# A change to a kernel

A Trainium2 kernel in Tile for eight cores. Each change is traced through the code before it is run; then its result is given, and at the end why.

## The inputs

From the reference program:

~~~python
kernel_name = 'mk_xattn_ffn_d2_seqx_r4_952b55'
~~~

The reference program's inputs, by name, type and shape, before any split over the cores:

~~~text
x: bfloat16 [8, 256, 256]
ctx_1024: bfloat16 [8, 256, 256]
L0_ffn_w_gate: bfloat16 [768, 256]
L0_ffn_w_up: bfloat16 [768, 256]
L0_ffn_w_down: bfloat16 [256, 768]
L1_xattn_Wq: bfloat16 [256, 256]
L1_xattn_bq: bfloat16 [256]
L1_xattn_Wk: bfloat16 [256, 256]
L1_xattn_bk: bfloat16 [256]
L1_xattn_Wv: bfloat16 [256, 256]
L1_xattn_bv: bfloat16 [256]
L1_xattn_Wo: bfloat16 [256, 256]
L1_xattn_bo: bfloat16 [256]
L1_ffn_W1: bfloat16 [8, 256, 512]
L1_ffn_b1: bfloat16 [8, 512]
L1_ffn_W2: bfloat16 [8, 512, 256]
L1_ffn_b2: bfloat16 [8, 256]
L1_ffn_Wr: bfloat16 [256, 8]
L1_ffn_br: bfloat16 [8]
~~~

## The kernel

This version passes the check below. Parts that the changes do not touch are left out, as marked.

~~~python
from concourse import mybir
import numpy as np
import ml_dtypes
BF = mybir.dt.bfloat16
F = mybir.dt.float32
I16 = mybir.dt.int16
I32 = mybir.dt.int32
U16 = mybir.dt.uint16
ALU = mybir.AluOpType
AX = mybir.AxisListType
ACT = mybir.ActivationFunctionType
CORES = ("core_a", "core_b", "hbm")
QMAX = 32767.0
NEG = -1.0e30
BOUND2 = 57600.0
def input_shard_spec():
    return {
        "x": (CORES, None, None),
        "ctx_1024": (CORES, None, None),
        "L0_ffn_w_gate": (CORES, None),
        "L0_ffn_w_up": (CORES, None),
        "L0_ffn_w_down": (CORES, None),
    }
def _mask():
    m = np.full((32, 32), NEG, np.float32)
    for s in range(2):
        for q in range(16):
            for k in range(q + 1):
                m[s * 16 + q, s * 16 + k] = 0.0
    return np.tile(m, (4, 8)).astype(ml_dtypes.bfloat16)
def _consts(nc):
    ident = nc.inline_tensor(np.eye(128, dtype=np.float32).astype(ml_dtypes.bfloat16), name="c_ident")
    identf = nc.inline_tensor(np.eye(128, dtype=np.float32), name="c_identf")
    mask = nc.inline_tensor(_mask(), name="c_mask")
    sel = np.zeros((2, 2, 128), np.float32)
    sel[0, 0] = 1
    sel[1, 1] = 1
    sel = nc.inline_tensor(sel, name="c_sel")
    blk = nc.inline_tensor(np.repeat(np.eye(4, dtype=np.float32), 32, axis=0).astype(ml_dtypes.bfloat16), name="c_blk")
    desc = nc.inline_tensor(np.tile(np.arange(8, 0, -1, dtype=np.float32), (128, 2)), name="c_desc")
    return ident, identf, mask, sel, desc, blk
def kernel(tc, ins, outs):
    nc = tc.nc
    out = outs[0]
    mm = nc.tensor.matmul
    V = nc.vector
    A = nc.scalar
    P = nc.gpsimd
    x, ctx = ins["x"], ins["ctx_1024"]
    c_ident, c_identf, c_mask, c_sel, c_desc, c_blk = _consts(nc)
    E = mybir.EngineType
# ... lines 52 to 57 left out
    ):
        def sb(shape, dt, name):
            return sp.tile(shape, dt, name=name)
        def ps2(dt=F):
            return pp2.tile([128, 2, 512 if dt is F else 1024], dt, name="w2b", tag="w2b")
        def ps1(dt=F):
            return pp1.tile([128, 512 if dt is F else 1024], dt, name="w1b", tag="w1b")
        xt = sb([128, 2, 256], BF, "xt")
        ct = sb([128, 2, 272], BF, "ct")
        ident = sb([128, 128], BF, "ident")
# ... lines 68 to 70 left out
        identf = sb([128, 128], F, "identf")
        sel = sb([2, 2, 128], F, "sel")
        desc = sb([128, 2, 8], F, "desc")
        blk = sb([128, 4], BF, "blk")
# ... lines 75 to 80 left out
        b1 = sb([32, 128], BF, "b1")
        b2 = sb([8, 256], BF, "b2")
        w1 = sb([128, 8, 2, 512], BF, "w1")
        w2 = sb([128, 8, 4, 256], BF, "w2")
        ones = sb([128, 512], BF, "ones")
        mhalf = sb([128, 2, 1], F, "mhalf")
        xn0 = sb([128, 2, 272], BF, "xn0")
# ... lines 88 to 98 left out
        V.memset(gst[:], 0.0)
        def load(eng, dst, src):
            eng.dma_start(out=dst, in_=src)
        S = nc.sync
# ... lines 103 to 105 left out
        load(A, wraw[:, 0], ins["L0_ffn_w_up"][:, :])
        load(S, wraw[:, 1], ins["L0_ffn_w_gate"][:, :])
        load(S, wraw[0:96, 2], ins["L0_ffn_w_down"].rearrange("o (q c) -> q o c", q=3))
        load(S, mask[:], c_mask[:])
        for i in range(4):
            base = (i % 2) * 128 + (i // 2) * 64
            load(S, vA[:, :, i, 0:16], ctx[0, base : base + 64, :].rearrange("(g s) (h d) -> (s h) g d", s=8, d=16))
        for n, nm in enumerate(("Wq", "Wk", "Wv", "Wo")):
            load(S, wx[:, n], ins["L1_xattn_" + nm].rearrange("(t p) c -> p t c", p=128))
        load(S, identf[:], c_identf[:])
        load(S, sel[:], c_sel[:])
        load(S, blk[:], c_blk[:])
        for n, nm in enumerate(("bq", "bk")):
            load(S, bst[:, n], ins["L1_xattn_" + nm].rearrange("(o c) -> o c", o=1))
        for n, nm in enumerate(("bv", "bo")):
            load(S, bvo[:, n], ins["L1_xattn_" + nm].rearrange("(o c) -> o c", o=1))
        load(S, desc[:].rearrange("p a b -> p (a b)"), c_desc[:])
        load(S, wr[:], ins["L1_ffn_Wr"].rearrange("(k p) e -> p k e", p=128))
        load(S, br[:], ins["L1_ffn_br"].rearrange("(o c) -> o c", o=1))
        load(S, b1[:], ins["L1_ffn_b1"].rearrange("e (k f) -> (e k) f", f=128))
        load(S, b2[:], ins["L1_ffn_b2"][:, :])
        for h in range(2):
            load(S, w1[:, 4 * h : 4 * h + 4].rearrange("p e k f -> p (e k) f"), ins["L1_ffn_W1"][4 * h : 4 * h + 4].rearrange("e (k p) f -> p (e k) f", p=128))
            load(S, w2[:, 4 * h : 4 * h + 4].rearrange("p e k f -> p (e k) f"), ins["L1_ffn_W2"][4 * h : 4 * h + 4].rearrange("e (k p) f -> p (e k) f", p=128))
        gu_all = sb([128, 4, 8, 96], BF, "gu_all")
        dn_all = sb([128, 6, 8, 32], BF, "dn_all")
        evs = [sb([2, 8, 1], F, f"ev{r}") for r in range(4)]
# ... lines 133 to 137 left out
        ) as cc:
            def bcast(dst, src, sem, pat):
                cc.remote_dma_broadcast_einops(dst, src, remote_sem=cc.sems[sem], repeat=pat)
                cc.wait_inc(cc.sems[sem], 16, acquire=[dst])
            def warm(n):
                w = ps1()
                for _ in range(n):
                    mm(w[:, 0:256], lhsT=ident[:], rhs=ones[:, 0:256], start=True, stop=True)
            def stats(src, tag):
                st = sb([128, 2, 6], F, "st" + tag)
                mv = sb([128, 2, 2], F, "mv" + tag)
                rs = sb([128, 2, 1], F, "rs" + tag)
                for t in range(2):
                    V.bn_stats(st[:, t], src[:, t])
                for t in range(2):
                    V.bn_aggr(mv[:, t], st[:, t])
                V.tensor_scalar(rs[:], mv[:, :, 1:2], 1e-5, None, ALU.add)
                P.tensor_tensor(rs[:], rs[:], mhalf[:], ALU.pow)
                return mv, rs
            def head_transpose(src, dst, engs):
                w = ps2()
                wv = w[:].rearrange("p b (h s) -> p (b h) s", s=64)
                for h in range(16):
                    for i in range(4):
                        mm(
                            wv[32 * i : 32 * i + 32, h],
                            lhsT=src[:, i % 2, 16 * h : 16 * h + 32],
                            rhs=ident[:, 64 * (i // 2) : 64 * (i // 2) + 64],
                            start=True, stop=True, tile_position=(0, 32 * i),
                        )
                for b, eng in enumerate(engs):
                    o = dst[:, :, 8 * b : 8 * b + 8].rearrange("p s h -> p h s")
                    if eng is V:
                        V.tensor_copy(o, wv[:, 8 * b : 8 * b + 8])
                    else:
                        A.copy(o, wv[:, 8 * b : 8 * b + 8])
            def transpose_tok(src, w):
                for k in range(2):
                    for t in range(2):
                        nc.tensor.transpose(w[:, 256 * k + 128 * t : 256 * k + 128 * t + 128], src[:, t, 128 * k : 128 * k + 128], ident[:])
            kT = sb([128, 64, 16], BF, "kT")
            qT = sb([128, 64, 16], BF, "qT")
            cT = sb([128, 2, 256], BF, "cT")
            head_transpose(ct, kT, (A, A))
            w = ps1(BF)
            transpose_tok(ct, w)
            A.copy(cT[:].rearrange("p k s -> p (k s)"), w[:, 0:512])
            mv0, rs0 = stats(xt[:], "0")
            wv3 = wraw[:].rearrange("p m (b k) -> p (m b) k", k=32)
            am = sb([96, 24], F, "am")
            V.tensor_reduce(am[:], wv3, AX.X, ALU.max, apply_absolute_value=True)
            for t in range(2):
                V.tensor_scalar(xn0[:, t, 0:256], xt[:, t], mv0[:, t, 0:1], rs0[:, t], ALU.subtract, ALU.mult)
            ws = sb([96, 24], F, "ws")
            V.tensor_scalar(ws[:], am[:], 1.0 / 7.0, 1e-12, ALU.mult, ALU.max)
            wri = sb([96, 24], F, "wri")
            V.reciprocal(wri[:], ws[:])
            wq = sb([96, 24, 32], F, "wq")
            P.tensor_tensor(wq[:], wv3, wri[:].unsqueeze(2).to_broadcast([96, 24, 32]), ALU.mult)
            P.memset(wqT[:], 0.0)
            head_transpose(xn0, qT, (V, A))
            PT = sb([128, 4, 8, 32], BF, "PT")
            nmx = sb([128, 4, 8], BF, "nmx")
            pe = sb([128, 4, 8, 32], BF, "pe")
            sps = [ps1() for _ in range(4)]
            wi = sb([96, 24, 32], I16, "wi")
            wc = sb([96, 24, 32], F, "wc")
            wd = sb([96, 24, 32], BF, "wd")
            def scores(i):
                s = sps[i]
                for j in range(4):
                    mm(
                        s[32 * j : 32 * j + 32, 0:256],
                        lhsT=ident[32 * i : 32 * i + 32, 32 * i : 32 * i + 32],
                        rhs=mask[32 * i : 32 * i + 32, :],
                        start=True, stop=False, tile_position=(32 * i, 32 * j), skip_group_check=True,
                    )
                for g in range(8):
                    for j in range(4):
                        cols = slice(g * 8 + 2 * j, g * 8 + 2 * j + 2)
                        mm(
                            s[32 * j : 32 * j + 32, 32 * g : 32 * g + 32],
                            lhsT=qT[32 * i : 32 * i + 16, cols, :].rearrange("p s h -> p (s h)"),
                            rhs=kT[32 * i : 32 * i + 16, cols, :].rearrange("p s h -> p (s h)"),
                            start=False, stop=False, tile_position=(32 * i, 32 * j), skip_group_check=True,
                        )
                V.tensor_reduce(nmx[:, i], s[:, 0:256].rearrange("p (g k) -> p g k", k=32), AX.X, ALU.max, negate=True)
            def soft(i):
                s = sps[i]
                mm(
                    s[:, 0:256].rearrange("p (g k) -> p g k", k=32), lhsT=ident[:],
                    rhs=nmx[:, i].unsqueeze(2).to_broadcast([128, 8, 32]), start=False, stop=True, skip_group_check=True,
                )
                A.activation(pe[:, i].rearrange("p g k -> p (g k)"), s[:, 0:256], ACT.Exp, scale=0.25)
            def ptrans(i):
                V.transpose(PT[:, i].rearrange("p g k -> p (g k)"), pe[:, i].rearrange("p g k -> p (g k)"))
            def av(i):
                for g in range(8):
                    for j in range(4):
                        mm(
                            ops[j // 2][32 * i : 32 * i + 32, j % 2, 32 * g : 32 * g + 32],
                            lhsT=vA[32 * j : 32 * j + 32, g, i, :],
                            rhs=PT[32 * j : 32 * j + 32, i, g, :],
                            start=True, stop=True, tile_position=(32 * j, 32 * i),
                        )
# ... lines 243 to 263 left out
            wT = sb([128, 3, 2, 96], BF, "wT")
            wTp = ps1(BF)
            for m in range(3):
                for k in range(2):
                    nc.tensor.transpose(wTp[:, (2 * m + k) * 96 : (2 * m + k) * 96 + 96], wdv[:, m, k], ident[0:96, 0:96])
            oT = sb([128, 16, 8, 4, 2], BF, "oT")
            for j in range(4):
                src = ops[j // 2][:, j % 2, 0:256].rearrange("p (g s q) -> p g s q", g=8, s=2)
                dst = oT[:, :, :, j, :].rearrange("p q g s -> p g s q")
                if j % 2:
                    A.copy(dst, src)
                else:
                    V.tensor_copy(dst, src)
            A.copy(wT[:].rearrange("p m k i -> p (m k i)"), wTp[:, 0:576])
            bcast(gu_all[:], wT[:, 0:2].rearrange("p m k i -> p (m k) i"), 0, "R p k i -> S p k R i")
            bcast(dn_all[:], wT[:, 2].rearrange("p k (q o) -> p (k q) o", q=3), 1, "R p k i -> S p k R i")
# ... lines 280 to 299 left out
            b1T = sb([128, 32], F, "b1T")
            KT = sb([128, 4, 256], BF, "KT")
            bcol = sb([128, 2, 4], F, "bcol")
            bvT = sb([128, 2], BF, "bvT")
            bob = sb([128, 256], F, "bob")
            k2m = sb([4, 1], F, "k2m")
            def prep_w(n):
                w = ps1(BF)
                transpose_tok(wx[:, n], w)
                if n < 2:
                    A.copy(wqT[:, n, :, :, 0:16], w[:, 0:512].rearrange("p (k h d) -> p k h d", k=2, d=16))
                else:
                    A.copy(wvoT[:, n - 2], w[:, 0:512].rearrange("p (k c) -> p k c", k=2))
            def prep_bias():
                w = ps1()
                for n in range(2):
                    for hg in range(4):
                        mm(w[:, 4 * n + hg : 4 * n + hg + 1], lhsT=bqk[:, n, 4 * hg : 4 * hg + 4].rearrange("p h d -> p (h d)"), rhs=ones[0:1, 0:1], start=True, stop=True)
                for k in range(2):
                    mm(w[:, 8 + k : 9 + k], lhsT=bvo[0:1, 0, 128 * k : 128 * k + 128], rhs=ones[0:1, 0:1], start=True, stop=True)
                A.copy(bcol[:].rearrange("p n g -> p (n g)"), w[:, 0:8])
                A.copy(bvT[:], w[:, 8:10])
            def proj(dst_ps, n, src, hg):
                o = dst_ps[:, 256 * (hg % 2) : 256 * (hg % 2) + 256]
                for k in range(2):
                    mm(o, lhsT=wqT[:, n, k, 4 * hg : 4 * hg + 4].rearrange("p h d -> p (h d)"), rhs=src[:, k], start=(k == 0), stop=(k == 1))
                return o
            def prep_kv():
                for hp in range(2):
                    w = ps1()
                    o = [proj(w, 1, cT, hg) for hg in (2 * hp, 2 * hp + 1)]
                    for b in range(2):
                        hg = 2 * hp + b
                        A.activation(KT[:, hg], o[b], ACT.Identity, bias=bcol[:, 1, hg : hg + 1])
                w = ps1()
                for t in range(2):
                    for k in range(2):
                        mm(w[:, 256 * t : 256 * t + 256], lhsT=cT[:, k, 128 * t : 128 * t + 128], rhs=wvoT[:, 0, k], start=(k == 0), stop=(k == 1))
                A.copy(V1[:, :, :, 0:16], w[:].rearrange("p (t h d) -> p t h d", t=2, d=16))
            def prep_o():
                prep_w(3)
                w = ps1(BF)
                nc.tensor.transpose(w[:, 0:32], b1[:], ident[0:32, 0:32])
                A.copy(b1T[:], w[:, 0:32])
                w = ps1()
                mm(w[:, 0:256], lhsT=ones[0:1, 0:128], rhs=bvo[:, 1], start=True, stop=False)
                for k in range(2):
                    mm(w[:, 0:256], lhsT=bvT[:, k : k + 1].to_broadcast([128, 128]), rhs=wvoT[:, 1, k], start=False, stop=(k == 1))
                A.copy(bob[:], w[:, 0:256])
            def norm2(src, dst, tag):
                sq = sb([128, 4, 256], BF, "sq" + tag)
                V.tensor_tensor(sq[:], src[:], src[:], ALU.mult)
                w = ps2()
                for b in range(2):
                    mm(w[0:4, b], lhsT=blk[:], rhs=sq[:, 2 * b : 2 * b + 2].rearrange("p g s -> p (g s)"), start=True, stop=True)
                V.tensor_reduce(dst[:], w[0:4].rearrange("p b f -> p (b f)"), AX.X, ALU.max)
            prep_bias()
            prep_w(1)
            prep_w(2)
            prep_w(0)
            prep_kv()
            def send_max(loc, n, r):
                tp = ps2()
                nc.tensor.transpose(tp[0:n, 0, 0:128], loc[:], identf[:])
                V.tensor_reduce(gst[0:n, r : r + 1], tp[0:n, 0, 0:128], AX.X, ALU.max)
                bcast(evs[r][:], gst[:, r : r + 1], 2 + r, "R p f -> S p R f")
            def recv_max(n, r, floor):
                gp = ps2()
                for f in range(n):
                    mm(gp[:, 0, 8 * f : 8 * f + 8], lhsT=sel[:, f], rhs=evs[r][:].rearrange("p r f -> p (r f)"), start=True, stop=True)
                u = sb([128, n], F, f"gu{r}")
                inv = sb([128, n], F, f"gi{r}")
                junk = sb([128, 8 * n], F, f"gj{r}")
                for f in reversed(range(n)):
                    V.tensor_scalar(junk[:, 8 * f : 8 * f + 8], gp[:, 0, 8 * f : 8 * f + 8], 1.0 / QMAX, floor, ALU.mult, ALU.max, accum_out=u[:, f : f + 1])
                V.reciprocal(inv[:], u[:])
                return u, inv
            def floor_over(s, tag):
                f = sb([128, 1], F, "fl" + tag)
                V.reciprocal(f[:], s)
                V.tensor_scalar(f[:], f[:], 1e-12, None, ALU.mult)
                return f[:]
# ... lines 382 to 385 left out
            am1 = sb([128, 2], F, "am1")
            V.tensor_reduce(am1[:], yc[:], AX.X, ALU.max, apply_absolute_value=True)
            lm = sb([128, 1], F, "lm0")
            lj = sb([128, 2], F, "lj0")
            V.tensor_tensor_reduce(lj[:], am1[:], rs1[:].rearrange("p t o -> p (t o)"), 1.0, 0.0, ALU.mult, ALU.max, accum_out=lm[:])
            send_max(lm, 1, 0)
            xn1 = sb([128, 2, 256], F, "xn1")
            for t in range(2):
                V.tensor_scalar(xn1[:, t], yc[:, t], rs1[:, t], None, ALU.mult)
            xp = ps1()
            for t in range(2):
                for k in range(2):
                    nc.tensor.transpose(xp[:, 256 * k + 128 * t : 256 * k + 128 * t + 128], xn1[:, t, 128 * k : 128 * k + 128], identf[:])
            norm2(KT, k2m, "k")
            prep_o()
            s1, i1 = recv_max(1, 0, 1e-12)
            xi = sb([128, 2, 256], I16, "xi")
            xq = sb([128, 2, 256], BF, "xq")
            V.tensor_scalar(xi[:, 0], xp[:, 0:256], i1[:], None, ALU.mult)
            A.activation(xi[:, 1], xp[:, 256:512], ACT.Copy, scale=i1[:])
            for k in range(2):
                V.tensor_copy(xq[:, k], xi[:, k])
            fl2 = floor_over(s1[:], "2")
            guv = gu_all[:].rearrange("p (m k) r i -> p m k (r i)", m=2)
            p01 = [[ps1(), ps1()] for _ in range(2)]
            p2 = ps2()
            def piece(m, p):
                return p01[p][m][:] if p < 2 else p2[:, m]
            lp = sb([128, 2, 3], F, "lp")
            for p in range(3):
                for m in range(2):
                    for c in (2 * p, 2 * p + 1):
                        for k in range(2):
                            mm(piece(m, p)[:, 256 * (c % 2) : 256 * (c % 2) + 256], lhsT=guv[:, m, k, 128 * c : 128 * c + 128], rhs=xq[:, k], start=(k == 0), stop=(k == 1))
                    if p < 2:
                        V.tensor_reduce(lp[:, m, p : p + 1], piece(m, p), AX.X, ALU.max, apply_absolute_value=True)
            for m in range(2):
                V.tensor_reduce(lp[:, m, 2:3], piece(m, 2), AX.X, ALU.max, apply_absolute_value=True)
            lg = sb([128, 2], F, "lg")
            V.tensor_reduce(lg[:], lp[:], AX.X, ALU.max)
            send_max(lg, 2, 1)
            u2, i2 = recv_max(2, 1, fl2)
            nu = sb([128, 3, 512], I16, "nu")
            ng = sb([128, 3, 512], I16, "ng")
            th = sb([128, 3, 512], F, "th")
# ... lines 431 to 456 left out
            for p in range(3):
                if p == 1:
                    A.activation(nf[:, p], ff[:, p], ACT.Copy, scale=i3[:])
                else:
                    V.tensor_scalar(nf[:, p], ff[:, p], i3[:], None, ALU.mult)
                V.tensor_tensor(ff[:, p], nf[:, p], nu[:, p], ALU.mult)
                V.tensor_reduce(l4[:, p : p + 1], ff[:, p], AX.X, ALU.max, apply_absolute_value=True)
            l4m = sb([128, 1], F, "l4m")
            V.tensor_reduce(l4m[:], l4[:], AX.X, ALU.max)
            warm(16)
            send_max(l4m, 1, 3)
            r4 = sb([128, 1], F, "r4")
            V.scalar_tensor_tensor(r4[:], u3[:], r3[:], s2[:, 0:1], ALU.mult, ALU.mult)
            fl4 = floor_over(r4[:], "4")
            warm(12)
            u4, i4 = recv_max(1, 3, fl4)
            no = sb([128, 3, 512], I16, "no")
            nob = sb([128, 6, 256], BF, "nob")
            V.tensor_scalar(no[:, 0], ff[:, 0], i4[:], None, ALU.mult)
            A.activation(no[:, 1], ff[:, 1], ACT.Copy, scale=i4[:])
            V.tensor_copy(nob[:, 0:2], no[:, 0].rearrange("p (c s) -> p c s", c=2))
            V.tensor_scalar(no[:, 2], ff[:, 2], i4[:], None, ALU.mult)
            V.tensor_copy(nob[:, 2:4], no[:, 1].rearrange("p (c s) -> p c s", c=2))
            V.tensor_copy(nob[:, 4:6], no[:, 2].rearrange("p (c s) -> p c s", c=2))
# ... lines 481 to 490 left out
            warm(16)
            xn2 = sb([128, 2, 256], BF, "xn2")
            mv2, rs2 = stats(x2[:], "2")
            x2b = sb([128, 2, 256], F, "x2b")
            for t in range(2):
                V.tensor_tensor(x2b[:, t], x2[:, t], bob[:], ALU.add)
            for t in range(2):
                V.tensor_scalar(xn2[:, t], x2[:, t], mv2[:, t, 0:1], rs2[:, t], ALU.subtract, ALU.mult)
            xT2 = sb([128, 2, 256], BF, "xT2")
            w = ps1(BF)
            transpose_tok(xn2, w)
            A.copy(xT2[:, 0], w[:, 0:256])
            V.tensor_copy(xT2[:, 1], w[:, 256:512])
            Qa = sb([128, 4, 256], BF, "Qa")
            for hp in range(2):
                w = ps1()
                o = [proj(w, 0, xT2, hg) for hg in (2 * hp, 2 * hp + 1)]
                V.tensor_scalar(Qa[:, 2 * hp], o[0], bcol[:, 0, 2 * hp : 2 * hp + 1], None, ALU.add)
                A.activation(Qa[:, 2 * hp + 1], o[1], ACT.Identity, bias=bcol[:, 0, 2 * hp + 1 : 2 * hp + 2])
            On = sb([128, 2, 256], BF, "On")
            rcd = sb([128, 2, 16], F, "rcd")
            q2m = sb([4, 1], F, "q2m")
            flag = sb([1, 1], I32, "flag")
            nd = [ps1(), ps1()]
            ndv = [n_[:, 0:272].rearrange("p (t h d) -> p t h d", t=2, d=17) for n_ in nd]
            tiles = {}
            def st(n):
                hg, hp = n // 2, n % 2
                s = ps2()
                for kt in range(2):
                    for h4 in (2 * hp, 2 * hp + 1):
                        mm(
                            s[:, h4 % 2, 256 * kt : 256 * kt + 256],
                            lhsT=KT[32 * h4 : 32 * h4 + 32, hg, 128 * kt : 128 * kt + 128],
                            rhs=Qa[32 * h4 : 32 * h4 + 32, hg, :],
                            start=True, stop=True, tile_position=(32 * h4, 0),
                        )
                px = rp.tile([128, 2, 2, 256], BF, name="pexp")
                A.activation(px[:].rearrange("p b k q -> p b (k q)"), s[:], ACT.Exp, scale=0.25)
                tiles[n] = px
            def pv(n):
                px = tiles.pop(n)
                for b in range(2):
                    for qt in range(2):
                        for kt in range(2):
                            mm(
                                ndv[n // 4][:, qt, (2 * n + b) % 8], lhsT=px[:, b, kt, 128 * qt : 128 * qt + 128],
                                rhs=V1[:, kt, 2 * n + b], start=(kt == 0), stop=(kt == 1),
                            )
            def normalize(half):
                hs = slice(8 * half, 8 * half + 8)
                for t in range(2):
                    V.reciprocal(rcd[:, t, hs], ndv[half][:, t, :, 16])
                    V.tensor_tensor(
                        On[:, t, 128 * half : 128 * half + 128].rearrange("p (h d) -> p h d", d=16), ndv[half][:, t, :, 0:16],
                        rcd[:, t, hs].unsqueeze(2).to_broadcast([128, 8, 16]), ALU.mult,
                    )
            def run(lo, hi):
                st(lo)
                for n in range(lo, hi):
                    if n + 1 < hi:
                        st(n + 1)
                    pv(n)
            def true_max():
                ngm = sb([128, 4, 2, 4, 32], BF, "ngm")
                P.memset(ngm[:], 0.0)
                for hg in range(4):
                    for hp in range(2):
                        s = ps2()
                        for h4 in (2 * hp, 2 * hp + 1):
                            for qt in range(2):
                                mm(
                                    s[:, h4 % 2, 256 * qt : 256 * qt + 256],
                                    lhsT=Qa[32 * h4 : 32 * h4 + 16, hg, 128 * qt : 128 * qt + 128],
                                    rhs=KT[32 * h4 : 32 * h4 + 16, hg, :],
                                    start=True, stop=True, tile_position=(32 * h4, 0),
                                )
                        V.tensor_reduce(
                            ngm[:, hg, :, 2 * hp : 2 * hp + 2, 16].rearrange("p q h -> p h q"),
                            s[:].rearrange("p b (q k) -> p b q k", q=2), AX.X, ALU.max, negate=True,
                        )
                    mp = ps1()
                    for qt in range(2):
                        mm(mp[:, 128 * qt : 128 * qt + 128], lhsT=ngm[:, hg, qt].rearrange("p h d -> p (h d)"), rhs=ident[:], start=True, stop=True)
                    V.tensor_tensor(Qa[:, hg], mp[:, 0:256], Qa[:, hg], ALU.add)
            norm2(Qa, q2m, "q")
            run(0, 2)
            fp = ps1()
            mm(fp[0:1, 0:1], lhsT=q2m[:], rhs=k2m[:], start=True, stop=True)
            V.tensor_scalar(flag[:], fp[0:1, 0:1], BOUND2, None, ALU.is_gt)
            run(2, 6)
            fv = nc.values_load(flag[0:1, 0:1], engines=[E.PE, E.DVE, E.Activation, E.Pool])
            with tc.If(fv != 0):
                true_max()
                run(0, 6)
            normalize(0)
            run(6, 8)
            normalize(1)
            OT = sb([128, 2, 256], BF, "OT")
            op = ps2()
            for k in range(2):
                w = ps1(BF)
                for t in range(2):
                    nc.tensor.transpose(w[:, 128 * t : 128 * t + 128], On[:, t, 128 * k : 128 * k + 128], ident[:])
                A.copy(OT[:, k], w[:, 0:256])
            for k in range(2):
                for t in range(2):
                    mm(op[:, t, 0:256], lhsT=OT[:, k, 128 * t : 128 * t + 128], rhs=wvoT[:, 1, k], start=(k == 0), stop=(k == 1))
            x3 = sb([128, 2, 256], F, "x3")
            for t in range(2):
                V.tensor_tensor(x3[:, t], op[:, t, 0:256], x2b[:, t], ALU.add)
            warm(14)
            xn3 = sb([128, 2, 256], BF, "xn3")
            mv3, rs3 = stats(x3[:], "3")
            for t in range(2):
                V.tensor_scalar(xn3[:, t], x3[:, t], mv3[:, t, 0:1], rs3[:, t], ALU.subtract, ALU.mult)
            xT3 = sb([128, 2, 256], BF, "xT3")
            w = ps1(BF)
            transpose_tok(xn3, w)
            A.copy(xT3[:, 0], w[:, 0:256])
            V.tensor_copy(xT3[:, 1], w[:, 256:512])
            hTs = [sb([128, 4, 256], BF, f"hT{e}") for e in range(8)]
            oh = sb([128, 2, 8], F, "oh")
            acc = sb([128, 2, 256], F, "acc")
            mine = sb([128, 2, 256], BF, "mine")
            ohb = sb([128, 2, 8], BF, "ohb")
            ohT = sb([8, 256], BF, "ohT")
            def router():
                rlp = ps1()
                rl = rlp[:, 0:16].rearrange("p (t e) -> p t e", t=2)
                for t in range(2):
                    mm(rl[:, t], lhsT=ones[0:1, 0:128], rhs=br[:], start=True, stop=False)
                    for k in range(2):
                        mm(rl[:, t], lhsT=xT3[:, k, 128 * t : 128 * t + 128], rhs=wr[:, k], start=False, stop=(k == 1))
                return rl
            def pick(rl):
                lmx = sb([128, 2, 1], F, "lmx")
                V.tensor_reduce(lmx[:], rl, AX.X, ALU.max)
                key = sb([128, 2, 8], F, "key")
                V.tensor_tensor(key[:], rl, lmx[:].to_broadcast([128, 2, 8]), ALU.is_equal)
                V.tensor_tensor(key[:], key[:], desc[:], ALU.mult)
                V.tensor_reduce(lmx[:], key[:], AX.X, ALU.max)
                V.tensor_tensor(oh[:], key[:], lmx[:].to_broadcast([128, 2, 8]), ALU.is_equal)
                V.tensor_copy(ohb[:], oh[:])
            def bias2():
                w = ps1(BF)
                for t in range(2):
                    nc.tensor.transpose(w[0:8, 128 * t : 128 * t + 128], ohb[:, t], ident[:])
                V.tensor_copy(ohT[:], w[0:8, 0:256])
            def bias2b():
                yb = ps1()
                for t in range(2):
                    mm(yb[:, 256 * t : 256 * t + 256], lhsT=ohT[:, 128 * t : 128 * t + 128], rhs=b2[:], start=True, stop=True)
                for t in range(2):
                    V.tensor_tensor(acc[:, t], yb[:, 256 * t : 256 * t + 256], x3[:, t], ALU.add)
            def up(e, nv):
                hpz = ps2()
                hvs = [hpz[:, f // 2, 256 * (f % 2) : 256 * (f % 2) + 256] for f in range(4)]
                for f in range(4):
                    for k in range(2):
                        mm(hvs[f], lhsT=w1[:, e, k, 128 * f : 128 * f + 128], rhs=xT3[:, k], start=(k == 0), stop=(k == 1))
                for f in range(4):
                    hv = hvs[f]
                    bias = b1T[:, 4 * e + f : 4 * e + f + 1]
                    if f < 4 - nv:
                        A.activation(hTs[e][:, f], hv, ACT.Relu, bias=bias)
                    else:
                        V.tensor_scalar(hTs[e][:, f], hv, bias, 0.0, ALU.add, ALU.max)
            def down(e, t):
                y = ps1()
                for f in range(4):
                    mm(y[:, 0:256], lhsT=hTs[e][:, f, 128 * t : 128 * t + 128], rhs=w2[:, e, f], start=(f == 0), stop=(f == 3))
                V.scalar_tensor_tensor((mine if e == 7 else acc)[:, t], y[:, 0:256], oh[:, t, e : e + 1], acc[:, t], ALU.mult, ALU.add)
            def emit(t):
                bcast(every[t][:], mine[:, t], 6 + t, "R p f -> S p R f")
                nc.sync.dma_start(out=out[:, 128 * t : 128 * t + 128, :].rearrange("r p c -> p r c"), in_=every[t][:])
            rl = router()
            up(0, 1)
            pick(rl)
            up(1, 1)
            bias2()
            up(2, 1)
            bias2b()
            for e in range(3, 8):
                down(e - 3, 0)
                up(e, 1)
            for e in range(5, 8):
                down(e, 0)
            emit(0)
            for e in range(8):
                down(e, 1)
            emit(1)
~~~

## The check

Each version is built for the chip and then run in the instruction-level simulator with its race detector on. The run must end, and the outputs must be finite and agree with the reference within bounds. A version can fail by a data race, a semaphore race, a deadlock, NaN or inf, wrong values, a read of memory that it has not written, or a refusal by the build. The simulator fills memory that was never written with NaN and refuses most reads of bytes that still belong to an earlier tile. Tile gives a tile its slot at its first write; tiles of one tag take their slots in the order in which the code first writes them, while other ready work may be reordered; a deadlock over slots is found when the kernel is built.

## Change 1, to the kernel above

~~~diff
--- before.py
+++ after.py
@@ -112,21 +112,27 @@
             load(S, vA[:, :, i, 0:16], ctx[0, base : base + 64, :].rearrange("(g s) (h d) -> (s h) g d", s=8, d=16))
         for n, nm in enumerate(("Wq", "Wk", "Wv", "Wo")):
             load(S, wx[:, n], ins["L1_xattn_" + nm].rearrange("(t p) c -> p t c", p=128))
+        def load1(e):
+            load(S, w1[:, e : e + 2].rearrange("p e k f -> p (e k) f"), ins["L1_ffn_W1"][e : e + 2].rearrange("e (k p) f -> p (e k) f", p=128))
+        def load2(eng, e):
+            load(eng, w2[:, e : e + 2].rearrange("p e k f -> p (e k) f"), ins["L1_ffn_W2"][e : e + 2].rearrange("e (k p) f -> p (e k) f", p=128))
+        load1(0)
         load(S, identf[:], c_identf[:])
         load(S, sel[:], c_sel[:])
         load(S, blk[:], c_blk[:])
+        load1(2)
         for n, nm in enumerate(("bq", "bk")):
             load(S, bst[:, n], ins["L1_xattn_" + nm].rearrange("(o c) -> o c", o=1))
         for n, nm in enumerate(("bv", "bo")):
             load(S, bvo[:, n], ins["L1_xattn_" + nm].rearrange("(o c) -> o c", o=1))
+        load1(4)
         load(S, desc[:].rearrange("p a b -> p (a b)"), c_desc[:])
         load(S, wr[:], ins["L1_ffn_Wr"].rearrange("(k p) e -> p k e", p=128))
         load(S, br[:], ins["L1_ffn_br"].rearrange("(o c) -> o c", o=1))
+        load1(6)
         load(S, b1[:], ins["L1_ffn_b1"].rearrange("e (k f) -> (e k) f", f=128))
         load(S, b2[:], ins["L1_ffn_b2"][:, :])
-        for h in range(2):
-            load(S, w1[:, 4 * h : 4 * h + 4].rearrange("p e k f -> p (e k) f"), ins["L1_ffn_W1"][4 * h : 4 * h + 4].rearrange("e (k p) f -> p (e k) f", p=128))
-            load(S, w2[:, 4 * h : 4 * h + 4].rearrange("p e k f -> p (e k) f"), ins["L1_ffn_W2"][4 * h : 4 * h + 4].rearrange("e (k p) f -> p (e k) f", p=128))
+        load2(S, 0)
         gu_all = sb([128, 4, 8, 96], BF, "gu_all")
         dn_all = sb([128, 6, 8, 32], BF, "dn_all")
         evs = [sb([2, 8, 1], F, f"ev{r}") for r in range(4)]
@@ -154,7 +160,7 @@
                 V.tensor_scalar(rs[:], mv[:, :, 1:2], 1e-5, None, ALU.add)
                 P.tensor_tensor(rs[:], rs[:], mhalf[:], ALU.pow)
                 return mv, rs
-            def head_transpose(src, dst, engs):
+            def head_transpose_k(src, dst):
                 w = ps2()
                 wv = w[:].rearrange("p b (h s) -> p (b h) s", s=64)
                 for h in range(16):
@@ -165,29 +171,48 @@
                             rhs=ident[:, 64 * (i // 2) : 64 * (i // 2) + 64],
                             start=True, stop=True, tile_position=(0, 32 * i),
                         )
-                for b, eng in enumerate(engs):
-                    o = dst[:, :, 8 * b : 8 * b + 8].rearrange("p s h -> p h s")
-                    if eng is V:
-                        V.tensor_copy(o, wv[:, 8 * b : 8 * b + 8])
-                    else:
-                        A.copy(o, wv[:, 8 * b : 8 * b + 8])
+                for b in range(2):
+                    A.copy(dst[:, 8 * b : 8 * b + 8], wv[:, 8 * b : 8 * b + 8])
+            def head_transpose_q(src, dst):
+                for b in range(2):
+                    w = ps1()
+                    wv = w[:].rearrange("p (h s) -> p h s", s=32)
+                    for h in range(16):
+                        for i in range(4):
+                            base = 64 * (i // 2) + 32 * b
+                            mm(
+                                wv[32 * i : 32 * i + 32, h],
+                                lhsT=src[:, i % 2, 16 * h : 16 * h + 32],
+                                rhs=ident[:, base : base + 32],
+                                start=True, stop=True, tile_position=(0, 32 * i),
+                            )
+                    (A.copy if b else V.tensor_copy)(dst[:, 32 * b : 32 * b + 32].rearrange("p s h -> p h s"), wv)
             def transpose_tok(src, w):
                 for k in range(2):
                     for t in range(2):
                         nc.tensor.transpose(w[:, 256 * k + 128 * t : 256 * k + 128 * t + 128], src[:, t, 128 * k : 128 * k + 128], ident[:])
-            kT = sb([128, 64, 16], BF, "kT")
+            def transpose_two(src, dst):
+                for k in range(2):
+                    w = ps1(BF)
+                    for t in range(2):
+                        nc.tensor.transpose(w[:, 128 * t : 128 * t + 128], src[:, t, 128 * k : 128 * k + 128], ident[:])
+                    if k:
+                        V.tensor_copy(dst[:, k], w[:, 0:256])
+                    else:
+                        A.copy(dst[:, k], w[:, 0:256])
+            kT = sb([128, 16, 64], BF, "kT")
             qT = sb([128, 64, 16], BF, "qT")
             cT = sb([128, 2, 256], BF, "cT")
-            head_transpose(ct, kT, (A, A))
+            head_transpose_k(ct, kT)
             w = ps1(BF)
             transpose_tok(ct, w)
             A.copy(cT[:].rearrange("p k s -> p (k s)"), w[:, 0:512])
             mv0, rs0 = stats(xt[:], "0")
+            for t in range(2):
+                V.tensor_scalar(xn0[:, t, 0:256], xt[:, t], mv0[:, t, 0:1], rs0[:, t], ALU.subtract, ALU.mult)
             wv3 = wraw[:].rearrange("p m (b k) -> p (m b) k", k=32)
             am = sb([96, 24], F, "am")
             V.tensor_reduce(am[:], wv3, AX.X, ALU.max, apply_absolute_value=True)
-            for t in range(2):
-                V.tensor_scalar(xn0[:, t, 0:256], xt[:, t], mv0[:, t, 0:1], rs0[:, t], ALU.subtract, ALU.mult)
             ws = sb([96, 24], F, "ws")
             V.tensor_scalar(ws[:], am[:], 1.0 / 7.0, 1e-12, ALU.mult, ALU.max)
             wri = sb([96, 24], F, "wri")
@@ -195,7 +220,7 @@
             wq = sb([96, 24, 32], F, "wq")
             P.tensor_tensor(wq[:], wv3, wri[:].unsqueeze(2).to_broadcast([96, 24, 32]), ALU.mult)
             P.memset(wqT[:], 0.0)
-            head_transpose(xn0, qT, (V, A))
+            head_transpose_q(xn0, qT)
             PT = sb([128, 4, 8, 32], BF, "PT")
             nmx = sb([128, 4, 8], BF, "nmx")
             pe = sb([128, 4, 8, 32], BF, "pe")
@@ -218,7 +243,7 @@
                         mm(
                             s[32 * j : 32 * j + 32, 32 * g : 32 * g + 32],
                             lhsT=qT[32 * i : 32 * i + 16, cols, :].rearrange("p s h -> p (s h)"),
-                            rhs=kT[32 * i : 32 * i + 16, cols, :].rearrange("p s h -> p (s h)"),
+                            rhs=kT[32 * i : 32 * i + 16, :, cols].rearrange("p h s -> p s h"),
                             start=False, stop=False, tile_position=(32 * i, 32 * j), skip_group_check=True,
                         )
                 V.tensor_reduce(nmx[:, i], s[:, 0:256].rearrange("p (g k) -> p g k", k=32), AX.X, ALU.max, negate=True)
@@ -270,7 +295,7 @@
             for j in range(4):
                 src = ops[j // 2][:, j % 2, 0:256].rearrange("p (g s q) -> p g s q", g=8, s=2)
                 dst = oT[:, :, :, j, :].rearrange("p q g s -> p g s q")
-                if j % 2:
+                if j // 2:
                     A.copy(dst, src)
                 else:
                     V.tensor_copy(dst, src)
@@ -337,22 +362,23 @@
                         mm(w[:, 256 * t : 256 * t + 256], lhsT=cT[:, k, 128 * t : 128 * t + 128], rhs=wvoT[:, 0, k], start=(k == 0), stop=(k == 1))
                 A.copy(V1[:, :, :, 0:16], w[:].rearrange("p (t h d) -> p t h d", t=2, d=16))
             def prep_o():
-                prep_w(3)
-                w = ps1(BF)
-                nc.tensor.transpose(w[:, 0:32], b1[:], ident[0:32, 0:32])
-                A.copy(b1T[:], w[:, 0:32])
-                w = ps1()
+                w = ps2(BF)
+                nc.tensor.transpose(w[:, 0, 0:32], b1[:], ident[0:32, 0:32])
+                A.copy(b1T[:], w[:, 0, 0:32])
+                w = ps2()[:, 0]
                 mm(w[:, 0:256], lhsT=ones[0:1, 0:128], rhs=bvo[:, 1], start=True, stop=False)
                 for k in range(2):
                     mm(w[:, 0:256], lhsT=bvT[:, k : k + 1].to_broadcast([128, 128]), rhs=wvoT[:, 1, k], start=False, stop=(k == 1))
                 A.copy(bob[:], w[:, 0:256])
-            def norm2(src, dst, tag):
+            def norm2(src, dst, tag, pool=None):
                 sq = sb([128, 4, 256], BF, "sq" + tag)
                 V.tensor_tensor(sq[:], src[:], src[:], ALU.mult)
-                w = ps2()
+                part = sb([4, 2], F, "sp" + tag)
                 for b in range(2):
-                    mm(w[0:4, b], lhsT=blk[:], rhs=sq[:, 2 * b : 2 * b + 2].rearrange("p g s -> p (g s)"), start=True, stop=True)
-                V.tensor_reduce(dst[:], w[0:4].rearrange("p b f -> p (b f)"), AX.X, ALU.max)
+                    w = ps1() if pool else ps2()[:, 0]
+                    mm(w[0:4, 0:512], lhsT=blk[:], rhs=sq[:, 2 * b : 2 * b + 2].rearrange("p g s -> p (g s)"), start=True, stop=True)
+                    V.tensor_reduce(part[:, b : b + 1], w[0:4, 0:512], AX.X, ALU.max)
+                V.tensor_reduce(dst[:], part[:], AX.X, ALU.max)
             prep_bias()
             prep_w(1)
             prep_w(2)
@@ -392,17 +418,19 @@
             xn1 = sb([128, 2, 256], F, "xn1")
             for t in range(2):
                 V.tensor_scalar(xn1[:, t], yc[:, t], rs1[:, t], None, ALU.mult)
-            xp = ps1()
+            xp = [ps1(), ps1()]
             for t in range(2):
                 for k in range(2):
-                    nc.tensor.transpose(xp[:, 256 * k + 128 * t : 256 * k + 128 * t + 128], xn1[:, t, 128 * k : 128 * k + 128], identf[:])
-            norm2(KT, k2m, "k")
-            prep_o()
+                    nc.tensor.transpose(xp[k][:, 128 * t : 128 * t + 128], xn1[:, t, 128 * k : 128 * k + 128], identf[:])
+            prep_w(3)
+            warm(3)
             s1, i1 = recv_max(1, 0, 1e-12)
             xi = sb([128, 2, 256], I16, "xi")
             xq = sb([128, 2, 256], BF, "xq")
-            V.tensor_scalar(xi[:, 0], xp[:, 0:256], i1[:], None, ALU.mult)
-            A.activation(xi[:, 1], xp[:, 256:512], ACT.Copy, scale=i1[:])
+            V.tensor_scalar(xi[:, 0], xp[0][:, 0:256], i1[:], None, ALU.mult)
+            A.activation(xi[:, 1], xp[1][:, 0:256], ACT.Copy, scale=i1[:])
+            for e in (2, 4, 6):
+                load2(A, e)
             for k in range(2):
                 V.tensor_copy(xq[:, k], xi[:, k])
             fl2 = floor_over(s1[:], "2")
@@ -424,6 +452,8 @@
             lg = sb([128, 2], F, "lg")
             V.tensor_reduce(lg[:], lp[:], AX.X, ALU.max)
             send_max(lg, 2, 1)
+            prep_o()
+            norm2(KT, k2m, "k")
             u2, i2 = recv_max(2, 1, fl2)
             nu = sb([128, 3, 512], I16, "nu")
             ng = sb([128, 3, 512], I16, "ng")
@@ -463,12 +493,12 @@
                 V.tensor_reduce(l4[:, p : p + 1], ff[:, p], AX.X, ALU.max, apply_absolute_value=True)
             l4m = sb([128, 1], F, "l4m")
             V.tensor_reduce(l4m[:], l4[:], AX.X, ALU.max)
-            warm(16)
+            warm(24)
             send_max(l4m, 1, 3)
             r4 = sb([128, 1], F, "r4")
             V.scalar_tensor_tensor(r4[:], u3[:], r3[:], s2[:, 0:1], ALU.mult, ALU.mult)
             fl4 = floor_over(r4[:], "4")
-            warm(12)
+            warm(3)
             u4, i4 = recv_max(1, 3, fl4)
             no = sb([128, 3, 512], I16, "no")
             nob = sb([128, 6, 256], BF, "nob")
@@ -497,16 +527,14 @@
             for t in range(2):
                 V.tensor_scalar(xn2[:, t], x2[:, t], mv2[:, t, 0:1], rs2[:, t], ALU.subtract, ALU.mult)
             xT2 = sb([128, 2, 256], BF, "xT2")
-            w = ps1(BF)
-            transpose_tok(xn2, w)
-            A.copy(xT2[:, 0], w[:, 0:256])
-            V.tensor_copy(xT2[:, 1], w[:, 256:512])
+            transpose_two(xn2, xT2)
             Qa = sb([128, 4, 256], BF, "Qa")
-            for hp in range(2):
-                w = ps1()
-                o = [proj(w, 0, xT2, hg) for hg in (2 * hp, 2 * hp + 1)]
-                V.tensor_scalar(Qa[:, 2 * hp], o[0], bcol[:, 0, 2 * hp : 2 * hp + 1], None, ALU.add)
-                A.activation(Qa[:, 2 * hp + 1], o[1], ACT.Identity, bias=bcol[:, 0, 2 * hp + 1 : 2 * hp + 2])
+            for hg in range(4):
+                o = proj(ps1(), 0, xT2, hg)
+                if hg % 2:
+                    A.activation(Qa[:, hg], o, ACT.Identity, bias=bcol[:, 0, hg : hg + 1])
+                else:
+                    V.tensor_scalar(Qa[:, hg], o, bcol[:, 0, hg : hg + 1], None, ALU.add)
             On = sb([128, 2, 256], BF, "On")
             rcd = sb([128, 2, 16], F, "rcd")
             q2m = sb([4, 1], F, "q2m")
@@ -551,8 +579,8 @@
                     if n + 1 < hi:
                         st(n + 1)
                     pv(n)
+            ngm = sb([128, 4, 2, 4, 32], BF, "ngm")
             def true_max():
-                ngm = sb([128, 4, 2, 4, 32], BF, "ngm")
                 P.memset(ngm[:], 0.0)
                 for hg in range(4):
                     for hp in range(2):
@@ -573,18 +601,35 @@
                     for qt in range(2):
                         mm(mp[:, 128 * qt : 128 * qt + 128], lhsT=ngm[:, hg, qt].rearrange("p h d -> p (h d)"), rhs=ident[:], start=True, stop=True)
                     V.tensor_tensor(Qa[:, hg], mp[:, 0:256], Qa[:, hg], ALU.add)
-            norm2(Qa, q2m, "q")
-            run(0, 2)
+            st(0)
+            st(1)
+            norm2(Qa, q2m, "q", ps1)
+            pv(0)
+            st(2)
             fp = ps1()
             mm(fp[0:1, 0:1], lhsT=q2m[:], rhs=k2m[:], start=True, stop=True)
             V.tensor_scalar(flag[:], fp[0:1, 0:1], BOUND2, None, ALU.is_gt)
-            run(2, 6)
+            pv(1)
+            st(3)
+            pv(2)
+            st(4)
+            pv(3)
+            normalize(0)
+            st(5)
+            pv(4)
             fv = nc.values_load(flag[0:1, 0:1], engines=[E.PE, E.DVE, E.Activation, E.Pool])
             with tc.If(fv != 0):
                 true_max()
-                run(0, 6)
-            normalize(0)
-            run(6, 8)
+                run(0, 4)
+                normalize(0)
+                st(4)
+                st(5)
+                pv(4)
+            st(6)
+            pv(5)
+            st(7)
+            pv(6)
+            pv(7)
             normalize(1)
             OT = sb([128, 2, 256], BF, "OT")
             op = ps2()
@@ -605,10 +650,7 @@
             for t in range(2):
                 V.tensor_scalar(xn3[:, t], x3[:, t], mv3[:, t, 0:1], rs3[:, t], ALU.subtract, ALU.mult)
             xT3 = sb([128, 2, 256], BF, "xT3")
-            w = ps1(BF)
-            transpose_tok(xn3, w)
-            A.copy(xT3[:, 0], w[:, 0:256])
-            V.tensor_copy(xT3[:, 1], w[:, 256:512])
+            transpose_two(xn3, xT3)
             hTs = [sb([128, 4, 256], BF, f"hT{e}") for e in range(8)]
             oh = sb([128, 2, 8], F, "oh")
             acc = sb([128, 2, 256], F, "acc")
@@ -633,48 +675,47 @@
                 V.tensor_tensor(oh[:], key[:], lmx[:].to_broadcast([128, 2, 8]), ALU.is_equal)
                 V.tensor_copy(ohb[:], oh[:])
             def bias2():
-                w = ps1(BF)
+                w = ps2(BF)[:, 0]
                 for t in range(2):
                     nc.tensor.transpose(w[0:8, 128 * t : 128 * t + 128], ohb[:, t], ident[:])
                 V.tensor_copy(ohT[:], w[0:8, 0:256])
             def bias2b():
-                yb = ps1()
+                yb = ps2()[:, 0]
                 for t in range(2):
                     mm(yb[:, 256 * t : 256 * t + 256], lhsT=ohT[:, 128 * t : 128 * t + 128], rhs=b2[:], start=True, stop=True)
-                for t in range(2):
-                    V.tensor_tensor(acc[:, t], yb[:, 256 * t : 256 * t + 256], x3[:, t], ALU.add)
+                V.tensor_tensor(x3[:].rearrange("p t c -> p (t c)"), yb, x3[:].rearrange("p t c -> p (t c)"), ALU.add)
             def up(e, nv):
-                hpz = ps2()
-                hvs = [hpz[:, f // 2, 256 * (f % 2) : 256 * (f % 2) + 256] for f in range(4)]
+                hz = [ps1(), ps1()]
                 for f in range(4):
                     for k in range(2):
-                        mm(hvs[f], lhsT=w1[:, e, k, 128 * f : 128 * f + 128], rhs=xT3[:, k], start=(k == 0), stop=(k == 1))
+                        mm(hz[f // 2][:, 256 * (f % 2) : 256 * (f % 2) + 256], lhsT=w1[:, e, k, 128 * f : 128 * f + 128], rhs=xT3[:, k], start=(k == 0), stop=(k == 1))
                 for f in range(4):
-                    hv = hvs[f]
+                    hv = hz[f // 2][:, 256 * (f % 2) : 256 * (f % 2) + 256]
                     bias = b1T[:, 4 * e + f : 4 * e + f + 1]
-                    if f < 4 - nv:
+                    if f < 2 or not nv:
                         A.activation(hTs[e][:, f], hv, ACT.Relu, bias=bias)
                     else:
                         V.tensor_scalar(hTs[e][:, f], hv, bias, 0.0, ALU.add, ALU.max)
             def down(e, t):
-                y = ps1()
+                y = ps2()[:, 0]
                 for f in range(4):
                     mm(y[:, 0:256], lhsT=hTs[e][:, f, 128 * t : 128 * t + 128], rhs=w2[:, e, f], start=(f == 0), stop=(f == 3))
-                V.scalar_tensor_tensor((mine if e == 7 else acc)[:, t], y[:, 0:256], oh[:, t, e : e + 1], acc[:, t], ALU.mult, ALU.add)
+                V.scalar_tensor_tensor((mine if e == 7 else acc)[:, t], y[:, 0:256], oh[:, t, e : e + 1], (x3 if e == 0 else acc)[:, t], ALU.mult, ALU.add)
             def emit(t):
                 bcast(every[t][:], mine[:, t], 6 + t, "R p f -> S p R f")
                 nc.sync.dma_start(out=out[:, 128 * t : 128 * t + 128, :].rearrange("r p c -> p r c"), in_=every[t][:])
             rl = router()
-            up(0, 1)
+            up(0, 0)
             pick(rl)
             up(1, 1)
+            up(2, 0)
             bias2()
-            up(2, 1)
+            up(3, 1)
             bias2b()
-            for e in range(3, 8):
-                down(e - 3, 0)
-                up(e, 1)
-            for e in range(5, 8):
+            for e in range(4, 8):
+                down(e - 4, 0)
+                up(e, e % 2)
+            for e in range(4, 8):
                 down(e, 0)
             emit(0)
             for e in range(8):
~~~

### Trace

1. The hunks, in the diff's order.
 - Loads: `w1` in four pieces of two experts on `S`; `w2[:, 0:2]` on `S`.
 - `head_transpose` splits into `_k` (ps2, contiguous copy) and `_q` (two ps1 tiles). `transpose_two` is new. `kT` becomes `[128, 16, 64]`. The `xn0` normalization moves up.
 - `scores`: `rhs` becomes a permuted view of `kT`.
 - `oT` copies: the engine is chosen by `j // 2`.
 - `prep_o` moves to ps2 and loses `prep_w(3)`; `norm2` reduces per bank through `part`.
 - `xp` becomes two ps1 tiles; `prep_w(3)` and `warm(3)` precede `recv_max`; `load2(A, e)` runs for 2, 4, 6.
 - `prep_o()` and `norm2(KT)` move behind `send_max(lg, 2, 1)`.
 - Warm counts change: 24 and 3.
 - `transpose_two` serves `xT2` and `xT3`; `Qa` uses one ps1 tile per `hg`.
 - `ngm` is hoisted; the attention schedule is written out around `tc.If`.
 - FFN: `up` uses two ps1 tiles, `down` and `bias2*` use ps2, and `x3` seeds the accumulation.

2. Loads. Do the pieces cover everything? `load1(0)`, `load1(2)`, `load1(4)`, `load1(6)` write `w1[:, 0:2]` through `w1[:, 6:8]`. `load2(S, 0)` and `for e in (2, 4, 6): load2(A, e)` write `w2` 0 to 7. Readers are `up` and `down`, later in the code, so Tile waits for the right pieces. Closed.

3. `head_transpose_q`. A ps1 tile has 512 fp32 columns, 16 heads × 32 tokens, one bank. For b=1, i=3, `base` = 64+32 = 96, and `ident[:, 96:128]` selects tokens 96..127. The old column s=32+x of `ident[:, 64:128]` is the same token. Copies go to `dst[:, 32:64]`. The largest `lhsT` slice is 16*15+32 = 272, the width of `xn0`. Columns 256..271 were already read by the passing code; their fill is left out and untouched. `xn0` is written before this read, and `mv0, rs0` before that. Closed.

4. `kT`. Copy: `dst[:, 8*b : 8*b+8]` is [128, 8, 64], the shape of `wv[:, 8b:8b+8]`. In `scores`, `kT[.., :, cols].rearrange("p h s -> p s h")` is [16, 2, 16] with steps 1 and 64. The streaming order is s then h, matching `qT`'s "(s h)" rows and the 32 output columns. The partitions come from dim 0, so the operand is encodable. The output is 2-D, 32 columns, while the moving side is 2×16. Does the builder want equal ranks? `soft` reshapes its output to match, but nothing printed states a rule; the counts agree. This stays a small build risk.

5. ps1/ps2 slots around the first FFN. Pool depths are in left-out lines, but the four `p01` tiles need four ps1 slots. `xp` holds two, `prep_w(3)` one, `warm(3)` one. `xp` frees after the `xi` writes, before `p01[1]` needs all four. While `p01` is live, `prep_o` and `norm2(KT)` take ps2 only. `p2` occupies one ps2 slot; `ops` already needs two. `tp`, the two `prep_o` tiles, the two `norm2` tiles and `gp` each end at one reader, so one spare slot serves them in order. Nothing waits on `gp` to free them. Closed.

6. Producers for moved reads. `wvoT[:, 1]` is written by `prep_w(3)` before `prep_o`; `bvT` by `prep_bias`; `KT` by `prep_kv`; `b1T` and `bob` are read only later. `k2m` is written before `fp`. `norm2` writes `part[:, 0:1]` and `part[:, 1:2]` before reducing `part`. Closed.

7. `Qa` and `transpose_two`. `proj(ps1(), 0, xT2, hg)` uses column half `hg % 2` of a fresh bank; all four `Qa[:, hg]` are written. `xT2[:, k]` both halves are written. Closed.

8. FFN tail. ps1: `rl` plus two for `up(0)`; `pick(rl)` frees `rl` before `up(1)` needs its second bank. `bias2b` adds `yb` to `x3` in place, one PSUM input to VectorE. `down(0, t)` reads `x3[:, t]` and first writes `acc[:, t]`; later experts read `acc`. `bias2b()` precedes `down(0, 0)` in the code. `up(e)` for 0..3 precedes the loop, and `down(e - 4, 0)` lags. Values agree with the old sum. Closed.

9. Attention order before the `If`. The code issues st(0), st(1), pv(0), st(2), pv(1), st(3), pv(2), st(4), pv(3), normalize(0), st(5), pv(4). At most two `pexp` tiles wait for pv, as in the old `run`. `nd[0]` is first written at pv(0), `nd[1]` at pv(4). With two `nd` tiles live, two ps1 slots remain for `fp` and `mp`. `normalize(0)` reads heads 0..7, from n=0..3, all done. Closed for slots.

10. The dictionary `tiles` across the `If`. `st(n)` makes `px = rp.tile(...)` and ends with `tiles[n] = px`; `pv(n)` does `tiles.pop(n)`. Before the `If`, st(5) has set `tiles[5]` to a tile, call it X, and pv(5) has not run. Is X what pv(5) reads after the `If`? The body of `with tc.If(fv != 0)` is traced by Python whatever the flag holds. It runs `run(0, 4)`, then `st(4)`, `st(5)`, `pv(4)`. Its `st(5)` stores a new tile Y under key 5; X has lost its only reference. After the block, `st(6)` and then `pv(5)` pops Y. So the matmuls `lhsT=px[:, b, kt, ...]` name Y on both paths.

11. Who writes Y? Only the `A.activation(px...)` inside the `If`. Is the branch taken? `flag` is `q2m*k2m > BOUND2`, squared norms above 57600, i.e. a norm product above 240. With 16-wide heads and layer-normed inputs that is a fallback for unusual data; ordinary drawn inputs leave the flag 0. The If body is then skipped and Y is never written at run time.

12. Could Y's slot happen to hold X's data? Tiles of tag `pexp` are numbered 0..5 before the `If` (X is 5) and 6..11 inside (Y is 11). With a strictly rotating pool of 2 or 3 buffers, Y would sit on X's bytes and the numbers would be right. The depth of `rp` is left out, and slots come from a free pool. Even on a match, those bytes were written as X; Y's own first write did not happen, so the read meets bytes that still belong to an earlier tile, which the check refuses. On a mismatch they are another n's probabilities.

13. Did the old code have this crossing? It had `run(2, 6)` before, `run(0, 6)` inside and `run(6, 8)` after; each `run` pops everything it makes, so no `pexp` tile crossed. `nd` tiles cross, but they are written outside too. `ngm` is written and read only inside. The suspicion of step 10 stands.

14. Weighing. Loads, transposes, slots and FFN sums close; the 3-D `rhs` leaves a small build risk. The fault met first is `pv(5)` after the `If`, reading a tile written only in the skipped branch, on every schedule with flag 0. It should show as a refused read of memory holding an earlier tile's data. The alternatives are that a slot coincidence lets it through, or that it shows as wrong values or a race with X's unread write.

Verdict before the run: it reads memory that it has not written, or goes out of bounds (chance of passing: 14 in 100).

### Result

The version read memory that it had not written, or went out of bounds.

~~~text
concourse.bass_interp.WorkerFailure: Worker process crashed during simulation: 1 (exit code 1), 2 (exit code 1), 3 (exit code 1), 4 (exit code 1), 5 (exit code 1), 6 (exit code 1), 7 (exit code 1), 8 (exit code 1)
Worker 1 raised RuntimeError: Attempt to read data for sbuf tensor pexp_1410 (id: 139) accessed memory that's potentially conflicting with
- pexp_1252 (line 556, id: 133)
(The other workers' errors are in this exception's `raised`, and on stderr.)
~~~

## Trying a fix

Steps 10 to 12 found this. The read tensor pexp_1410 (id 139) is step 12's Y, which pv(5) pops after the skipped If; pexp_1252 (id 133), six ids earlier, fits X. The repair must consume key 5 inside each region that makes it.

~~~diff
--- before.py
+++ after.py
@@ -618,4 +618,5 @@
             st(5)
             pv(4)
+            pv(5)
             fv = nc.values_load(flag[0:1, 0:1], engines=[E.PE, E.DVE, E.Activation, E.Pool])
             with tc.If(fv != 0):
@@ -626,6 +627,6 @@
                 st(5)
                 pv(4)
+                pv(5)
             st(6)
-            pv(5)
             st(7)
             pv(6)
~~~

With these lines pv(5) reads X before the If and Y inside it, so no pexp tile crosses the block. nd[1] and On are written on both paths. At most two pexp tiles are pending anywhere, as before, so no new slot is needed. The remaining risk is a second fault in the FFN tail or the output broadcasts, which this run may not have reached; the build itself, including the permuted kT operand, already passed. Chance of passing: 86 in 100.

The patched version passed the check.

The run confirms the cure: `pexp` tiles no longer cross the block. The arm was likely not executed, and the patched version was not run on a chip. The patch changes the order: `pv(5)` no longer stands between `st(6)` and `st(7)`. The first try's "must consume key 5 inside each region" is too strong: one tile for key 5, written on both paths, would also do. No other printed place needs mending.

## Why change 1 failed

The rule comes from the check and the message: bytes belong to the tile last written there, and a skipped arm writes nothing. Before the change, each `run` popped all that it made. Whether a chip is harmed is unclear: if the inner tile shares the address of the outer n=5 tile, the bytes are right; otherwise another tile's data is used. The message points to the first case in this build, if `pexp_1252` is X, as the ids six apart suggest. The depth of `rp` is left out.

The trace in hindsight. The forecast was right, and by the right cause. Steps 10 and 11 decided it. Step 8 holds: with four ps1 slots, `rl` and `up(0)` take three, the first bank of `up(1)` takes the fourth, and the second takes one freed by `pick(rl)` or by the readers of `up(0)`, all of which stand before it in the code. Step 5 is false in that `gp` ends at one reader: `recv_max(2, 1, fl2)` reads it twice, once for each `f`; both reads are in one loop on VectorE, so its slot argument holds. Step 11 is false in "a norm product above 240": the matmul into `fp` has four rows in `q2m` and `k2m` and sums four products, so the flag can be set with no single norm product above 240; that the branch was skipped still stands. Its "layer-normed inputs" is also false for the keys: `Qa` comes from the normalized `xn2`, but `KT` is projected from `cT`, the transpose of `ct`, and no printed line normalizes `ct`.

Step 12's numbering recounts: six tiles before the `If`, then `run(0, 4)`, `st(4)` and `st(5)` make 6 to 11. Its slot coincidence rested on the left-out depth of `rp`; the message suggests that it occurred and that the check refused the read all the same, as the step said, but that `pexp_1252` is X is inferred from the ids. The ps1 and ps2 depths in steps 5 and 9 were also inferred. The first run settles that the build accepted the permuted `rhs` of step 4, and the pass of the patched version leaves no second fault that the check finds on these inputs.

To carry over. When a schedule is written out around a `tc.If`, check each Python-held tile that is made before the block and read after it: if the arm rebinds the name to a new tile, the later read names a tile that the skipped arm never wrote.
